# A change to a kernel

A Trainium2 kernel in raw Bass. Each change is traced through the code before it is run; then its result is given, and at the end why.

## The inputs

The reference program's inputs, by name, type and shape:

~~~text
x: float32 [6250, 128]
src: int32 [106250]
dst: int32 [106250]
edge_attr_128: float32 [106250, 128]
edge_weight: float32 [106250]
L0_gnn_W: float32 [128, 128]
L0_gnn_b: float32 [128]
L1_gnn_W1: float32 [128, 128]
L1_gnn_b1: float32 [128]
L1_gnn_W2: float32 [128, 128]
L1_gnn_b2: float32 [128]
L2_gnn_W1: float32 [384, 128]
L2_gnn_b1: float32 [128]
L2_gnn_W2: float32 [128, 128]
L2_gnn_b2: float32 [128]
L2_gnn_W3: float32 [128, 128]
L2_gnn_b3: float32 [128]
L2_gnn_Wd1: float32 [128, 512]
L2_gnn_bd1: float32 [512]
L2_gnn_Wd2: float32 [512, 128]
L2_gnn_bd2: float32 [128]
L2_gnn_g1: float32 [128]
L2_gnn_beta1: float32 [128]
L2_gnn_g2: float32 [128]
L2_gnn_beta2: float32 [128]
L3_gnn_W: float32 [256, 128]
~~~

## The kernel

This version passes the check below. Parts that the changes do not touch are left out, as marked.

~~~python
import concourse.bass as bass
from concourse import mybir
from contextlib import ExitStack
P = 128
N_NODES = 6250
N_EDGES = 106250
BLOCKS = -(-N_NODES // P)
NODES = BLOCKS * P
GROUP = 7
GROUPS = BLOCKS // GROUP
SPAN = GROUP * P
HALF = 8
BATCH = 4
ITERATIONS = -(-N_EDGES // (P * HALF * 2))
CHUNKS = ITERATIONS * HALF * 2
EDGES = CHUNKS * P
CHUNKS_AHEAD = CHUNKS + 2 * HALF
STEPS = CHUNKS // BATCH
WIDE = NODES + P
ROW = P + 1
EPS = 1e-5
TABLES = BATCH
ZERO_PARTS = 10
ZERO_COLS = WIDE * ROW // P // ZERO_PARTS
def gnn_program(nc, x, edge_attr_t, first_dst, dst_t, src_t, weight_t, w0_t, w1, w2, e_w1, e_w2, e_w3,
                e_wd1, e_wd2, w_last, row_vectors, e_b1, e_b2, e_bd1, out):
    f32, bf16, i32, u32 = mybir.dt.float32, mybir.dt.bfloat16, mybir.dt.int32, mybir.dt.uint32
    ALU = mybir.AluOpType
    ACT = mybir.ActivationFunctionType
    AX = mybir.AxisListType
    ds = bass.ds
    with ExitStack() as ctx:
        def sb(name, shape, dt=f32):
            return ctx.enter_context(nc.sbuf_tensor(name, shape, dt))
        def sem(name):
            return ctx.enter_context(nc.semaphore(name))
        def dram(name, shape, dt=f32):
            return nc.dram_tensor(name, shape, dt, kind="Internal").ap()
# ... lines 39 to 46 left out
        X = sb("X", [P, BLOCKS, P])
# ... lines 48 to 51 left out
        wt = sb("wt", [P, CHUNKS])
        first = sb("first", [1, CHUNKS], i32)
        rowI = sb("rowI", [P, CHUNKS], i32)
        dstI = rowI
# ... lines 56 to 63 left out
        WL = sb("WL", [P, 2, P])
# ... lines 65 to 79 left out
        count_row = sb("count_row", [1, WIDE])
        count = sb("count", [P, BLOCKS])
        dinv = sb("dinv", [P, BLOCKS])
        cinv = sb("cinv", [P, BLOCKS])
        space = sb("space", [P, 8 * HALF * P])
        def in_space(at, *shape):
            n = shape[0] * shape[1]
            return space[:, at:at + n].rearrange("p (a b) -> p a b", b=shape[1])
# ... lines 88 to 90 left out
        PQ = in_space(0, GROUP, 2 * P)
        HD = in_space(0, 4, SPAN)
        SG = in_space(0, TABLES, GROUP * ROW)
        S1 = acc[:, 0:GROUP * ROW]
        IX = [sb(f"IX{b}", [P, HALF], i32) for b in range(2)]
        rows3 = [sb(f"rows3{b}", [3, HALF * P], bf16) for b in range(2)]
        OT = [sb(f"OT{b}", [P, BATCH, P]) for b in range(2)]
        ET = [sb(f"ET{b}", [P, BATCH, P]) for b in range(2)]
# ... lines 99 to 103 left out
        R = [sb(f"R{b}", [P, BATCH, ROW]) for b in range(2)]
        RX = [sb(f"RX{b}", [P, BATCH], i32) for b in range(2)]
        stage = sb("stage", [P, SPAN])
        firstF = stage[0:1, 0:CHUNKS]
        A = sb("A", [P, GROUP, P])
        V = sb("V", [P, GROUP, P])
        T = sb("T", [P, GROUP, P])
        TX = sb("TX", [P, GROUP, P])
        XT = sb("XT", [P, SPAN])
        HT = V[:].rearrange("p a b -> p (a b)")
        repeats = HT[:, 0:CHUNKS]
        low_bits, high_bits = XT[:, 0:CHUNKS], HT[:, 0:CHUNKS]
        dstF = TX[:].rearrange("p a b -> p (a b)")[:, 0:CHUNKS]
        stats = [sb(f"stats{n}", [P, GROUP, 6]) for n in range(2)]
        mv = [sb(f"mv{n}", [P, GROUP, 2]) for n in range(2)]
        var = [sb(f"var{n}", [P, GROUP]) for n in range(2)]
        root = [sb(f"root{n}", [P, GROUP]) for n in range(2)]
        rstd = [sb(f"rstd{n}", [P, GROUP]) for n in range(2)]
        rstd_dinv = sb("rstd_dinv", [P, GROUP])
        degree = sb("degree", [P, GROUP])
        per_degree = sb("per_degree", [P, GROUP])
        minus_half = sb("minus_half", [P, GROUP])
        B = sb("B", [P, GROUP, P])
        ps = ctx.enter_context(nc.psum_tensor("ps", [P, 8, 512], f32))
        N_LOADS = 17 + 10
        loaded = sem("loaded")
        made_iota = sem("made_iota")
        dve_step = sem("dve_step")
        setup_bc = sem("setup_bc")
        setup_dloc = sem("setup_dloc")
        setup_tr = sem("setup_tr")
        setup_ev = sem("setup_ev")
        rows_out = sem("rows_out")
        zeroed = sem("zeroed")
        gate = {n: sem(f"gate_{n}") for n in ("pool", "act", "dve", "sp")}
        idx_ready = [[sem(f"idx_ready{k}{b}") for b in range(2)] for k in range(4)]
        gathered = [[sem(f"gathered{k}{b}") for b in range(2)] for k in range(4)]
# ... lines 141 to 151 left out
        count_in = sem("count_in")
        deg_made = sem("deg_made")
        root_made = sem("root_made")
        acc_staged = [sem(f"acc_staged{s}") for s in range(4)]
        product = [sem(f"product{s}") for s in range(5)]
        product_read = [sem(f"product_read{s}") for s in range(5)]
        var_ready = [sem(f"var_ready{s}") for s in range(6)]
        root_ready = [sem(f"root_ready{s}") for s in range(6)]
        t_ready = [sem(f"t_ready{s}") for s in range(5)]
        t_stored = [sem(f"t_stored{s}") for s in range(5)]
# ... lines 162 to 199 left out
        def bank(n, k=1):
            return ps[:, n:n + k, :].rearrange("p a b -> p (a b)")
        def blocks_of(ap, width=P, n=GROUP):
            return ap[:, 0:n * width].rearrange("p (a b) -> p a b", b=width)
        def along(ap, n=P):
            return ap.unsqueeze(2).broadcast_to([ap.shape[0], ap.shape[1], n])
        def over(ap, n):
            return ap.unsqueeze(1).broadcast_to([ap.shape[0], n, ap.shape[1]])
        def acc_group(g):
            return acc[:, ds(g * SPAN, SPAN)]
        def x_group(g):
            return X[:, ds(g * GROUP, GROUP), :]
        def window_starts(eng, kind, c, n):
            _, starts = nc.values_load_multi_w_load_instructions(
                first[0:1, ds(c, n)], engines=[kind], min_val=0, max_val=NODES - 1,
                skip_runtime_bounds_check_because="destinations are node numbers")
            return list(starts)
        class Steps:
            def __init__(self, eng):
                self.eng, self.base, self.k, self.i, self.per = eng, 0, 0, None, 0
            def __call__(self, ins):
                self.go(ins)
                self.wait(0)
            def go(self, ins):
                ins.then_inc(dve_step, 1)
                self.k += 1
            def wait(self, back):
                n = self.base + self.k - back
                self.eng.wait_ge(dve_step, n if self.i is None else self.i * self.per + n)
            def enter(self, i, per, start=0):
                self.base += self.k - start * per
                self.i, self.per, self.k = i, per, 0
                self.start = start
            def leave(self, end):
                assert self.k == self.per, (self.k, self.per)
                self.base += end * self.per
                self.i, self.k = None, 0
        @block.sync
        def _(sp):
            SP = mybir.EngineType.SP
            for tile, source in [
                (dstI[:], dst_t), (first[:], first_dst), (srcI[:, 0:CHUNKS], src_t), (wt[:], weight_t),
                (W0[:], w0_t), (W1[:], w1), (W2[:], w2),
                (EW1[:], e_w1.rearrange("(a p) n -> p a n", p=P)), (EW2[:], e_w2), (EW3[:], e_w3),
# ... lines 244 to 267 left out
            def store_groups(s, table, ready):
                rows = table[0:NODES, :].rearrange("(b p) d -> p b d", p=P)
                with sp.Fori(0, GROUPS) as g:
                    sp.wait_ge(ready, g + 1)
                    sp.dma_start(rows[:, ds(g * GROUP, GROUP), :], T[:]).then_inc(t_stored[s], 16)
            store_groups(0, table1, t_ready[0])
            store_groups(1, table2, t_ready[1])
            def load_rows3(b, c, done):
                sp.dma_start(rows3[b][:], edge_rows3[:, ds(c, HALF), :].rearrange("r c e -> r (c e)")
                             ).then_inc(done, 16)
# ... lines 278 to 292 left out
            def load_edges(i, b):
                c = i * 2 * HALF + b * HALF
                if not (type(i) is int and i == 0):
                    sp.wait_ge(h1_product, i * 4 + (2 * b - 2))
                sp.sem_inc(gate["sp"], 1)
                sp.dma_start(Gw[b].rearrange("p a b -> p (a b)"), edge_attr_t[:, ds(c * P, HALF * P)]
                             ).then_inc(e_loaded[b], 16)
                load_rows3(b, c, e_loaded[b])
                for j, n0 in enumerate(window_starts(sp, SP, c, HALF)):
                    sp.dma_start(Win[b][:, j, :], table_q[ds(n0, P), :]).then_inc(q_loaded[b], 16)
# ... lines 303 to 309 left out
            def load_last(i, b):
                c = i * 2 * HALF + b * HALF
                if not (type(i) is int and i == 0):
                    sp.wait_ge(l_bc, i * 4 + (2 * b - 2))
                load_rows3(b, c, l_rows[b])
                if not (type(i) is int and i == 0):
                    sp.wait_ge(m_product, i * 4 + (2 * b - 2))
                sp.sem_inc(gate["sp"], 1)
                for j, n0 in enumerate(window_starts(sp, SP, c, HALF)):
                    sp.dma_start(Win[b][:, j, :], table_x[ds(n0, P), :]).then_inc(l_win[b], 16)
# ... lines 320 to 326 left out
            def load_sums(g):
                sp.wait_ge(sums_used, g)
                for t in range(TABLES):
                    rows = sums_d[t][0:NODES, :].rearrange("(b p) d -> p b d", p=P)
                    sp.dma_start(SG[:, t, :].rearrange("p (a b) -> p a b", b=ROW),
                                 rows[:, ds(g * GROUP, GROUP), :]).then_inc(sums_in, 16)
# ... lines 333 to 335 left out
            sp.wait_ge(out_stored, 16 * GROUPS)
        @block.gpsimd
        def _(pool):
            nc.gpsimd.iota(iotaI, pattern=[[1, P]], base=0, channel_multiplier=0).then_inc(made_iota, 1)
            nc.gpsimd.iota(iopI[:], pattern=[[0, 1]], base=0, channel_multiplier=1).then_inc(made_iota, 1)
            nc.gpsimd.memset(zeros[:], 0.0).then_inc(made_iota, 1)
            nc.gpsimd.memset(acc[:], 0.0).then_inc(made_iota, 1)
            nc.gpsimd.memset(count_row[:], 0.0).then_inc(made_iota, 1)
            nc.gpsimd.memset(minus_half[:], -0.5).then_inc(made_iota, 1)
            nc.gpsimd.memset(srcI[:, CHUNKS:CHUNKS_AHEAD], 0).then_inc(made_iota, 1)
            pool.wait_ge(made_iota, 7)
            pool.wait_ge(loaded, 16 * N_LOADS)
            def gather_half(k, table, used, i, b):
                pool.wait_ge(idx_ready[k][b], i + 1)
                if used is not None:
                    pool.wait_ge(used[b], i)
                elif not (type(i) is int and i == 0):
                    pool.wait_ge(h1_product, i * 4 + (2 * b - 2))
                pool.sem_inc(gate["pool"], 1)
                for j in range(HALF):
                    pool.indirect_dma_start(
                        G[b][:, j, :], None, table,
                        bass.IndirectOffsetOnAxis(ap=IX[b][:, j:j + 1].bitcast(u32), axis=0),
                    ).then_inc(gathered[k][b], 16)
            def gathers(k, table, used):
                for b in range(2):
                    gather_half(k, table, used, 0, b)
                with pool.Fori(1, ITERATIONS) as i:
                    for b in range(2):
                        gather_half(k, table, used, i, b)
            def rsqrt(s, n, z):
                pool.wait_ge(var_ready[s], n + 1)
                nc.gpsimd.tensor_tensor(rstd[z][:], var[z][:], minus_half[:], ALU.pow).then_inc(root_ready[s], 1)
            gathers(0, x, scaled)
            pool.wait_ge(t_stored[0], 16 * GROUPS)
            gathers(1, table1, summed[1])
            pool.wait_ge(t_stored[1], 16 * GROUPS)
            gathers(2, table2, summed[2])
            pool.wait_ge(acc_staged[2], GROUPS)
            nc.gpsimd.memset(acc[:], 0.0).then_inc(acc_clear, 1)
            pool.wait_ge(pq_stored, 32 * GROUPS)
            gathers(3, table_p, None)
            rsqrt(3, 0, 0)
            def mlp_part(g):
                rsqrt(3, g + 1, 0)
                rsqrt(4, g * 2, 1)
                rsqrt(4, g * 2 + 1, 1)
            with pool.Fori(0, GROUPS - 1) as g:
                mlp_part(g)
            rsqrt(4, 2 * GROUPS - 2, 1)
            rsqrt(4, 2 * GROUPS - 1, 1)
            pool.wait_ge(zeroed, 16 * TABLES * ZERO_PARTS)
            with pool.Fori(0, ITERATIONS * 2) as i:
                for q in range(2):
                    t = i * 2 + q
                    pool.wait_ge(r_ready, t + 1)
                    for j in range(BATCH):
                        pool.wait_ge(scattered[j], t * 16)
                        pool.sem_inc(gate["pool"], 1)
                        pool.indirect_dma_start(
                            sums_d[j],
                            bass.IndirectOffsetOnAxis(ap=RX[q][:, j:j + 1].bitcast(u32), axis=0),
                            R[q][:, j, :], None, compute_op=ALU.add,
                        ).then_inc(scattered[j], 16)
                    pool.sem_inc(r_free, 1)
        @block.scalar
        def _(act):
            act.wait_ge(made_iota, 7)
            act.wait_ge(loaded, 16 * N_LOADS)
            def indices(k, b, i):
                nc.scalar.copy(IX[b][:], srcI[:, ds(i * 2 * HALF + b * HALF, HALF)]).then_inc(idx_ready[k][b], 1)
            def indices_ahead(k):
                for b in range(2):
                    indices(k, b, 0)
                with act.Fori(0, ITERATIONS) as i:
                    for b in range(2):
                        act.wait_ge(gathered[k][b], i * (16 * HALF) + 16 * HALF)
                        act.sem_inc(gate["act"], 1)
                        indices(k, b, i + 1)
            for b in range(2):
                indices(0, b, 0)
            with act.Fori(0, ITERATIONS) as i:
                for b in range(2):
                    act.wait_ge(gathered[0][b], i * (16 * HALF) + 16 * HALF)
                    act.sem_inc(gate["act"], 1)
                    indices(0, b, i + 1)
                    act.wait_ge(summed[0][b], i)
                    act.sem_inc(gate["act"], 1)
                    for j in range(HALF):
                        last = nc.scalar.activation(Gw[b][:, j, :], G[b][:, j, :], ACT.Copy,
                                                    scale=wt[:, ds(i * 2 * HALF + b * HALF + j, 1)])
                    last.then_inc(scaled[b], 1)
            def set_acc(s, g):
                act.wait_ge(turned[s], g + 1)
                act.sem_inc(gate["act"], 1)
                nc.scalar.copy(acc_group(g), bank(2, 2)[:, 0:SPAN]).then_inc(acc_set[s], 1)
            def stage_group(s, g):
                act.wait_ge(product[s], g)
                act.sem_inc(gate["act"], 1)
                nc.scalar.copy(stage[:], acc_group(g)).then_inc(acc_staged[s], 1)
            def group_root(s, g):
                act.wait_ge(var_ready[s], g + 1)
                nc.scalar.activation(root[0][:], var[0][:], ACT.Sqrt).then_inc(root_ready[s], 1)
            def all_added(k):
                for b in range(2):
                    act.wait_ge(added[k][b], ITERATIONS)
            all_added(0)
            stage_group(0, 0)
            stage_group(0, 1)
            group_root(0, 0)
            act.wait_ge(deg_made, 1)
            nc.scalar.activation(dinv[:], dinv[:], ACT.Sqrt).then_inc(root_made, 1)
            set_acc(0, 0)
            with act.Fori(1, GROUPS - 1) as g:
                stage_group(0, g + 1)
                group_root(0, g)
                set_acc(0, g)
            group_root(0, GROUPS - 1)
            set_acc(0, GROUPS - 1)
            for t in range(TABLES):
                parts = sums_d[t].rearrange("n d -> (n d)").rearrange("(a p f) -> a p f", p=P, f=ZERO_COLS)
                for a in range(ZERO_PARTS):
                    act.dma_start(parts[a], zeros[:]).then_inc(zeroed, 16)
            indices_ahead(1)
            all_added(1)
            stage_group(1, 0)
            with act.Fori(0, GROUPS - 1) as g:
                stage_group(1, g + 1)
                set_acc(1, g)
            set_acc(1, GROUPS - 1)
            indices_ahead(2)
            def project(g):
                act.wait_ge(turned[2], g + 1)
                act.wait_ge(pq_product, g)
                nc.scalar.copy(XT[:], bank(2, 2)[:, 0:SPAN]).then_inc(acc_set[2], 1)
                act.wait_ge(pq_product, g + 1)
                act.wait_ge(pq_stored, g * 32)
                nc.scalar.copy(PQ, bank(4, 4)[:, 0:GROUP * 2 * P].rearrange("p (a b) -> p a b", b=2 * P)
                               ).then_inc(pq_ready, 1)
            all_added(2)
            stage_group(2, 0)
            with act.Fori(0, GROUPS - 1) as g:
                stage_group(2, g + 1)
                group_root(2, g)
                project(g)
            group_root(2, GROUPS - 1)
            project(GROUPS - 1)
            def relu_h1(t, par):
                act.wait_ge(h1_product, t + 1)
                if not (type(t) is int and t < 2):
                    act.wait_ge(h2_product, t - 1)
                nc.scalar.activation(H1[par][:].rearrange("p a b -> p (a b)"), bank(2 + par), ACT.Relu,
                                     bias=eb1[:, 0:1]).then_inc(h1_ready, 1)
            def edge_iteration(i):
                for s in range(4):
                    t = i * 4 + s
                    relu_h1(t, s % 2)
                    if s % 2 == 0:
                        act.wait_ge(gathered[3][s // 2], i * (16 * HALF) + 16 * HALF)
                        act.sem_inc(gate["act"], 1)
                        indices(3, s // 2, i + 1)
            for b in range(2):
# ... lines 498 to 501 left out
            def hidden(g):
                act.wait_ge(turned[3], g + 1)
                act.wait_ge(ffn_product, g)
                nc.scalar.copy(XT[:], bank(2, 2)[:, 0:SPAN]).then_inc(acc_set[3], 1)
                for h in range(4):
                    for z in range(2):
                        act.wait_ge(hid_product, g * 8 + (2 * h + z + 1))
                        nc.scalar.activation(HD[:, h, z * (SPAN // 2):(z + 1) * (SPAN // 2)],
                                             bank(4 + z)[:, 0:SPAN // 2], ACT.Relu,
                                             bias=ebd1[:, h:h + 1]).then_inc(hid_ready, 1)
# ... lines 512 to 520 left out
            def weigh(i, q, b, t, par):
                act.wait_ge(m_product, t + 1)
                if not (type(t) is int and t < 2):
                    act.wait_ge(r_product, t - 1)
                act.sem_inc(gate["act"], 1)
                c = i * 2 * HALF + (b * HALF + q * BATCH)
                for j in range(BATCH):
                    nc.scalar.activation(Mw[par][:, j, 0:P], bank(2 + par)[:, j * P:(j + 1) * P], ACT.Copy,
                                         scale=wt[:, ds(c + j, 1)])
                nc.scalar.copy(Mw[par][:, :, P:ROW], wt[:, ds(c, BATCH)].unsqueeze(2)).then_inc(m_ready, 1)
            def evacuate_r(i, q, b, t, par):
                act.wait_ge(r_product, t + 1)
                if not (type(t) is int and t < 1):
                    act.wait_ge(r_free, t)
                act.sem_inc(gate["act"], 1)
                nc.scalar.copy(RX[par][:], rowI[:, ds(i * 2 * HALF + (b * HALF + q * BATCH), BATCH)])
                nc.scalar.copy(R[par][:], bank(4, 2).rearrange("p (a b) -> p a b", b=256)[:, :, 0:ROW]
                               ).then_inc(r_ready, 1)
            def last_iteration(i, start):
                for s in range(4):
                    t = i * 4 + s
                    weigh(i, s % 2, s // 2, t, s % 2)
                    if s == 0:
                        if not start:
                            evacuate_r(i - 1, 1, 1, t - 1, 1)
                    else:
                        evacuate_r(i, (s - 1) % 2, (s - 1) // 2, t - 1, (s - 1) % 2)
            last_iteration(0, True)
            with act.Fori(1, ITERATIONS) as i:
                last_iteration(i, False)
            evacuate_r(ITERATIONS - 1, 1, 1, STEPS - 1, 1)
            def evacuate_last(g):
                act.wait_ge(turned[4], g + 1)
                act.wait_ge(product[4], g)
                nc.scalar.copy(XT[:], bank(2, 2)[:, 0:SPAN])
                nc.scalar.copy(HT[:], bank(4, 2)[:, 0:SPAN]).then_inc(acc_set[4], 1)
            def finish(g):
                group_root(5, g)
                act.wait_ge(t_ready[4], g + 1)
                act.dma_start(out.rearrange("(b p) d -> p b d", p=P)[:, ds(g * GROUP, GROUP), :], A[:]
                              ).then_inc(out_stored, 16)
            evacuate_last(0)
            with act.Fori(0, GROUPS - 1) as g:
                evacuate_last(g + 1)
                finish(g)
            finish(GROUPS - 1)
        @block.vector
        def _(dve):
            DVE = mybir.EngineType.DVE
            step = Steps(dve)
            VB0, VB1, VB2, VB3, VBD2, VG1, VBE1, VG2, VBE2, VB2E = range(10)
            dve.wait_ge(made_iota, 2)
# ... lines 573 to 591 left out
            nc.vector.tensor_copy(dloc[:, 0:CHUNKS], dstI[:])
            nc.vector.tensor_copy(firstF, first[:]).then_inc(setup_dloc, 1)
            dve.wait_ge(setup_dloc, 1)
            dve.wait_ge(setup_bc, 1)
# ... lines 596 to 609 left out
            def make_onehot(k, i, b):
                nc.vector.tensor_tensor(O[b], over(iota[:], HALF),
                                        along(dloc[:, ds(i * 2 * HALF + b * HALF, HALF)]),
                                        ALU.is_equal).then_inc(onehot[k][b], 1)
            def sums(k):
# ... lines 615 to 617 left out
                with dve.Fori(0, ITERATIONS) as i:
                    step.enter(i, per)
                    for b in range(2):
                        c = i * 2 * HALF + b * HALF
                        dve.wait_ge(summed[k][b], i + 1)
                        starts = window_starts(dve, DVE, c, HALF)
                        def add(j):
                            step.go(nc.vector.tensor_tensor(acc[:, ds(starts[j], P)], acc[:, ds(starts[j], P)],
                                                            bank(2 * b, 2)[:, j * P:(j + 1) * P], ALU.add))
                        def add_count(j):
                            step.go(nc.vector.tensor_tensor(count_row[0:1, ds(starts[j], P)],
                                                            count_row[0:1, ds(starts[j], P)],
                                                            bank(4 + 2 * b, 2)[0:1, j * P:(j + 1) * P], ALU.add))
                        for j in range(HALF):
# ... lines 632 to 649 left out
                            if k == 2 and j in (0, 3):
                                dve.sem_inc(eq_made[j // 3], 1)
                        if k == 0:
                            step.wait(0)
                        dve.sem_inc(added[k][b], 1)
                        make_onehot(k, i + 1, b)
                    step.leave(ITERATIONS)
            def statistics(s, source, z=0):
                for j in range(GROUP):
                    last = nc.vector.bn_stats(stats[z][:, j, :], source[:, j, :])
                step(last)
                dve.sem_inc(gate["dve"], 1)
                for j in range(GROUP):
                    last = nc.vector.bn_aggr(mv[z][:, j, :], stats[z][:, j, :])
                step(last)
                nc.vector.tensor_scalar(var[z][:], mv[z][:, :, 1], EPS, None, ALU.add).then_inc(var_ready[s], 1)
            def invert_root(s, g):
                dve.wait_ge(root_ready[s], g + 1)
                step(nc.vector.reciprocal(rstd[0][:], root[0][:]))
            def normalise(to, source, z=0, scale=None):
                scale = rstd[z] if scale is None else scale
                for j in range(GROUP):
                    last = nc.vector.tensor_scalar(to[:, j, :], source[:, j, :], mv[z][:, j, 0:1], scale[:, j:j + 1],
                                                   ALU.subtract, ALU.mult)
                return last
            def scaled_by(to, source, by, g, row):
                for j in range(GROUP):
                    last = nc.vector.scalar_tensor_tensor(to[:, j, :], source[:, j, :],
                                                          by[:, ds(g * GROUP + j, 1)], vec[:, row, :],
                                                          ALU.mult, ALU.add)
                return last
            D = blocks_of(bank(0, 2))
            dve.wait_ge(made_iota, 5)
            sums(0)
            dve.sem_inc(counted, 1)
            def wait_t_free(s, g):
                dve.wait_ge(t_stored[s], g * 16)
                dve.wait_ge(turned[s], g)
            def group0(g, start):
                dve.wait_ge(t_ready[0], g)
                dve.wait_ge(product[0], g + 1)
                nc.vector.scalar_tensor_tensor(A[:], D, 0.0, x_group(g), ALU.max, ALU.add
                                               ).then_inc(product_read[0], 1)
                dve.wait_ge(product_read[0], g + 1)
                statistics(0, A[:])
                invert_root(0, g)
                normalise(x_group(g), A[:])
                if start:
                    dve.wait_ge(count_in, 16)
                    nc.vector.tensor_scalar(dinv[:], count[:], 1.0, None, ALU.add).then_inc(deg_made, 1)
                    nc.vector.reciprocal(cinv[:], count[:])
                    dve.wait_ge(root_made, 1)
                    step(nc.vector.reciprocal(dinv[:], dinv[:]))
                step(nc.vector.tensor_tensor(rstd_dinv[:], rstd[0][:], dinv[:, ds(g * GROUP, GROUP)], ALU.mult))
                wait_t_free(0, g)
                dve.sem_inc(gate["dve"], 1)
                normalise(T[:], A[:], 0, rstd_dinv).then_inc(t_ready[0], 1)
            group0(0, True)
            with dve.Fori(1, GROUPS) as g:
                step.enter(g, 4, 1)
                group0(g, False)
                step.leave(GROUPS)
            dve.wait_ge(acc_set[0], GROUPS)
            sums(1)
            with dve.Fori(0, GROUPS) as g:
                dve.wait_ge(t_ready[1], g)
                dve.wait_ge(product[1], g + 1)
                scaled_by(A[:], D, dinv, g, VB1).then_inc(product_read[1], 1)
                dve.wait_ge(product_read[1], g + 1)
                wait_t_free(1, g)
                nc.vector.scalar_tensor_tensor(T[:], A[:], 0.0, along(dinv[:, ds(g * GROUP, GROUP)]),
                                               ALU.max, ALU.mult).then_inc(t_ready[1], 1)
            dve.wait_ge(acc_set[1], GROUPS)
            sums(2)
            step(nc.vector.tensor_scalar(repeats, repeats, 1.0, None, ALU.min))
            step(nc.vector.tensor_scalar(dstF, srcF[:], -1.0, trash[:, 0:1], ALU.mult, ALU.add))
            step(nc.vector.tensor_tensor(dstF, dstF, repeats, ALU.mult))
            nc.vector.tensor_tensor(rowI[:], dstF, srcF[:], ALU.add).then_inc(row_index, 1)
            with dve.Fori(0, GROUPS) as g:
                step.enter(g, 4)
                dve.wait_ge(t_ready[2], g)
                dve.wait_ge(product[2], g + 1)
                scaled_by(A[:], D, dinv, g, VB2).then_inc(product_read[2], 1)
                dve.wait_ge(product_read[2], g + 1)
                step(nc.vector.tensor_tensor(A[:], A[:], x_group(g), ALU.add))
                statistics(2, A[:])
                invert_root(2, g)
                normalise(x_group(g), A[:])
                dve.wait_ge(turned[2], g)
                dve.sem_inc(gate["dve"], 1)
                normalise(T[:], A[:]).then_inc(t_ready[2], 1)
                step.leave(GROUPS)
            dve.wait_ge(acc_clear, 1)
            def spread(t, par):
                dve.wait_ge(e_positions, t + 1)
                if not (type(t) is int and t < 2):
                    dve.wait_ge(h1_product, t - 1)
                nc.vector.tensor_scalar(OT[par][:].rearrange("p a b -> p (a b)"), bank(par), iop[:, 0:1], None,
                                        ALU.is_equal).then_inc(ot_made, 1)
            def edge_onehot(i, b, t):
                if not (type(t) is int and t < 4):
                    dve.wait_ge(e_summed, t - 2)
                nc.vector.tensor_tensor(O[b][:], over(iota[:], HALF),
                                        along(dloc[:, ds(i * 2 * HALF + b * HALF, HALF)]),
                                        ALU.is_equal).then_inc(o_made, 1)
            def max_h2(t, par):
                dve.wait_ge(h2_product, t + 1)
                if not (type(t) is int and t < 2):
                    dve.wait_ge(e_summed, t - 1)
                nc.vector.tensor_tensor(H2[par][:], blocks_of(bank(4), P, BATCH), over(minus_b2[:], BATCH),
                                        ALU.max).then_inc(h2_ready, 1)
            def edge_adds(i, s, t):
                dve.wait_ge(e_summed, t + 1)
                starts = window_starts(dve, DVE, i * 2 * HALF + s * BATCH, BATCH)
                for j, n0 in enumerate(starts):
                    step.wait(0)
                    step.go(nc.vector.tensor_tensor(acc[:, ds(n0, P)], acc[:, ds(n0, P)],
                                                    bank(5 + s % 2)[:, j * P:(j + 1) * P], ALU.add))
                    yield
                step.wait(0)
                dve.sem_inc(e_added, 1)
            def edge_iteration(i, start, end):
                for s in range(4):
# ... lines 773 to 792 left out
            with dve.Fori(1, ITERATIONS - 1) as i:
                step.enter(i, 4 * BATCH, 1)
                edge_iteration(i, False, False)
                step.leave(ITERATIONS - 1)
# ... lines 797 to 801 left out
            MLP = blocks_of(bank(6, 2))
            def before_mlp(g):
                dve.wait_ge(product[3], g + 1)
                scaled_by(A[:], D, cinv, g, VB3).then_inc(product_read[3], 1)
                dve.wait_ge(product_read[3], g + 1)
                step(nc.vector.tensor_tensor(A[:], A[:], x_group(g), ALU.add))
                statistics(3, A[:])
            def mlp_input(g):
                dve.wait_ge(root_ready[3], g + 1)
                dve.sem_inc(gate["dve"], 1)
                step(normalise(A[:], A[:]))
                step(nc.vector.tensor_tensor(A[:], A[:], over(vec[:, VG1, :], GROUP), ALU.mult))
                dve.wait_ge(turned[3], g)
                nc.vector.tensor_tensor(V[:], A[:], over(vec[:, VBE1, :], GROUP), ALU.add).then_inc(v_ready, 1)
                dve.wait_ge(v_ready, g + 1)
            def behind_mlp(g):
                dve.wait_ge(ffn_product, g + 1)
                statistics(4, MLP, 1)
            def layer_end(g):
                dve.wait_ge(root_ready[4], g * 2 + 1)
                dve.sem_inc(gate["dve"], 1)
                normalise(B[:], MLP, 1).then_inc(ffn_read, 1)
                dve.wait_ge(ffn_read, g + 1)
# ... lines 825 to 827 left out
                statistics(4, B[:], 1)
                dve.wait_ge(root_ready[4], g * 2 + 2)
                dve.wait_ge(t_stored[3], g * 16)
                dve.sem_inc(gate["dve"], 1)
                normalise(x_group(g), B[:], 1)
                normalise(T[:], B[:], 1).then_inc(t_ready[3], 1)
# ... lines 834 to 836 left out
            with dve.Fori(0, GROUPS - 1) as g:
                step.enter(g, 3 + 2 + 2 + 5)
                before_mlp(g + 1)
                behind_mlp(g)
# ... lines 841 to 845 left out
            def last_spread(i, s, t, par):
                dve.wait_ge(l_bc, t + 1)
                if not (type(t) is int and t < 2):
                    dve.wait_ge(m_product, t - 1)
                nc.vector.tensor_scalar(OT[par][:].rearrange("p a b -> p (a b)"), bank(6 * par), iop[:, 0:1], None,
                                        ALU.is_equal).then_inc(l_ot, 1)
                if not (type(t) is int and t < 2):
                    dve.wait_ge(r_product, t - 1)
                nc.vector.tensor_tensor(ET[par][:], blocks_of(bank(6 * par + 1), P, BATCH),
                                        along(srcF[:, ds(i * 2 * HALF + s * BATCH, BATCH)]), ALU.is_equal
                                        ).then_inc(l_eq, 1)
# ... lines 857 to 861 left out
            def mean_rows(g):
                dve.wait_ge(sums_in, g * (16 * TABLES) + 16 * TABLES)
                nc.vector.tensor_reduce(S1, SG.rearrange("p t n -> p n t"), axis=AX.X, op=ALU.add
                                        ).then_inc(sums_used, 1)
                dve.wait_ge(sums_used, g + 1)
                S1v = S1.rearrange("p (a b) -> p a b", b=ROW)
                step(nc.vector.tensor_scalar(degree[:], S1v[:, :, P], 1e-6, None, ALU.add))
                step(nc.vector.reciprocal(per_degree[:], degree[:]))
                dve.wait_ge(turned[4], g)
                dve.sem_inc(gate["dve"], 1)
                nc.vector.tensor_copy(T[:], x_group(g))
                nc.vector.tensor_tensor(TX[:], S1v[:, :, 0:P], along(per_degree[:]), ALU.mult).then_inc(tx_ready, 1)
                dve.wait_ge(tx_ready, g + 1)
            def result(g):
                dve.wait_ge(product[4], g + 1)
                dve.wait_ge(out_stored, g * 16)
                nc.vector.tensor_tensor(A[:], D, x_group(g), ALU.add).then_inc(product_read[4], 1)
                dve.wait_ge(product_read[4], g + 1)
                statistics(5, A[:])
                invert_root(5, g)
                dve.sem_inc(gate["dve"], 1)
                normalise(A[:], A[:]).then_inc(t_ready[4], 1)
            mean_rows(0)
            with dve.Fori(0, GROUPS - 1) as g:
                step.enter(g, 2 + 3)
                mean_rows(g + 1)
                result(g)
                step.leave(GROUPS - 1)
            result(GROUPS - 1)
        @block.tensor
        def _(pe):
            mm = nc.tensor.matmul
            pe.wait_ge(setup_dloc, 1)
            half_c = CHUNKS // 2
            for z in range(2):
                last = mm(bank(z)[:, 0:half_c], ones[0:1, :], firstF[0:1, z * half_c:(z + 1) * half_c],
                          start=True, stop=True)
            last.then_inc(setup_bc, 1)
            pe.wait_ge(setup_dloc, 2)
# ... lines 901 to 931 left out
            def dense(s, weight, g):
                pe.wait_ge(acc_staged[s], g + 1)
                pe.wait_ge(product_read[s], g)
                for j in range(GROUP):
                    if s == 0:
                        mm(bank(0, 2)[:, j * P:(j + 1) * P], ones[0:1, :], vec[0:1, 0, :], start=True, stop=False)
                    last = mm(bank(0, 2)[:, j * P:(j + 1) * P], stage[:, j * P:(j + 1) * P], weight[:],
                              start=(s != 0), stop=True)
                last.then_inc(product[s], 1)
            def turn(s, tile, ready, n, at=2):
                for j in range(GROUP):
                    last = nc.tensor.transpose(bank(at, 2)[:, j * P:(j + 1) * P], tile[:, j, :], ident[:])
                return last
            def skewed(s, weight, tail):
                dense(s, weight, 0)
                with pe.Fori(0, GROUPS - 1) as g:
                    dense(s, weight, g + 1)
                    tail(g)
                tail(GROUPS - 1)
            def tail_t(s):
                def tail(g):
                    pe.wait_ge(t_ready[s], g + 1)
                    pe.wait_ge(acc_set[s], g)
                    turn(s, T, None, g).then_inc(turned[s], 1)
                return tail
            def tail_pq(g):
                tail_t(2)(g)
                pe.wait_ge(acc_set[2], g + 1)
                pe.wait_ge(pq_ready, g)
                for j in range(GROUP):
                    last = mm(bank(4, 4)[:, j * 256:(j + 1) * 256], XT[:, j * P:(j + 1) * P],
                              EW1[:, 1:3, :].rearrange("p a b -> p (a b)"), start=True, stop=True)
                last.then_inc(pq_product, 1)
# ... lines 965 to 971 left out
            def spread_positions(i, b, q, t, par):
                pe.wait_ge(e_loaded[b], i * 32 + 32)
                if not (type(t) is int and t < 2):
                    pe.wait_ge(ot_made, t - 1)
                mm(bank(par), pick_dst[:], rows3[b][:, q * 512:(q + 1) * 512], start=True, stop=True
                   ).then_inc(e_positions, 1)
            def first_product(i, b, q, t, par):
                pe.wait_ge(ot_made, t + 1)
                pe.wait_ge(gathered[3][b], i * (16 * HALF) + 16 * HALF)
                pe.wait_ge(q_loaded[b], i * (16 * HALF) + 16 * HALF)
                if not (type(t) is int and t < 2):
                    pe.wait_ge(h1_ready, t - 1)
                for j in range(BATCH):
                    to = bank(2 + par)[:, j * P:(j + 1) * P]
                    mm(to, G[b][:, q * BATCH + j, :], ident[:], start=True, stop=False, is_transpose=True)
                    mm(to, EW1[:, 0, :], Gw[b][:, q * BATCH + j, :], start=False, stop=False)
                    last = mm(to, Win[b][:, q * BATCH + j, :], OT[par][:, j, :], start=False, stop=True)
                last.then_inc(h1_product, 1)
            def second_product(t, par):
                pe.wait_ge(h1_ready, t + 1)
                if not (type(t) is int and t < 1):
                    pe.wait_ge(h2_ready, t)
                for j in range(BATCH):
                    to = bank(4)[:, j * P:(j + 1) * P]
                    last = mm(to, H1[par][:, j, :], EW2[:], start=True, stop=True)
                last.then_inc(h2_product, 1)
            def window_sums(i, b, q, t, par):
                pe.wait_ge(h2_ready, t + 1)
                pe.wait_ge(o_made, i * 2 + (b + 1))
                if not (type(t) is int and t < 2):
                    pe.wait_ge(e_added, t - 1)
                for j in range(BATCH):
                    last = mm(bank(5 + par)[:, j * P:(j + 1) * P], H2[par][:, j, :], O[b][:, q * BATCH + j, :],
                              start=True, stop=True)
                last.then_inc(e_summed, 1)
# ... lines 1007 to 1052 left out
            def last_bc(i, b, q, t):
                pe.wait_ge(l_rows[b], i * 16 + 16)
                if not (type(t) is int and t < 2):
                    pe.wait_ge(l_eq, t - 1)
                mm(bank(6 * q), pick_dst[:], rows3[b][:, q * 512:(q + 1) * 512], start=True, stop=True)
                mm(bank(6 * q + 1), pick_src[:], rows3[b][:, q * 512:(q + 1) * 512], start=True, stop=True
                   ).then_inc(l_bc, 1)
            def last_rows(i, b, q, t, par):
                pe.wait_ge(l_ot, t + 1)
                pe.wait_ge(l_win[b], i * (16 * HALF) + 16 * HALF)
                if not (type(t) is int and t < 2):
                    pe.wait_ge(m_ready, t - 1)
                for j in range(BATCH):
                    last = mm(bank(2 + par)[:, j * P:(j + 1) * P], OT[par][:, j, :], Win[b][:, q * BATCH + j, :],
                              start=True, stop=True)
                last.then_inc(m_product, 1)
            def last_merge(t, par):
                pe.wait_ge(m_ready, t + 1)
                pe.wait_ge(l_eq, t + 1)
                if not (type(t) is int and t < 1):
                    pe.wait_ge(r_ready, t)
                for j in range(BATCH):
                    last = mm(bank(4, 2)[:, j * 256:j * 256 + ROW], ET[par][:, j, :], Mw[par][:, j, :],
                              start=True, stop=True)
                last.then_inc(r_product, 1)
            def last_iteration(i, start, end):
                for s in range(4):
                    t = i * 4 + s
                    if s < 3:
                        last_bc(i, (s + 1) // 2, (s + 1) % 2, t + 1)
                    elif not end:
                        last_bc(i + 1, 0, 0, t + 1)
                    last_rows(i, s // 2, s % 2, t, s % 2)
                    if not (start and s == 0):
                        last_merge(t - 1, (s + 1) % 2)
# ... lines 1088 to 1093 left out
            def turn_last(g):
                pe.wait_ge(tx_ready, g + 1)
                pe.wait_ge(acc_set[4], g)
                for j in range(GROUP):
                    nc.tensor.transpose(bank(2, 2)[:, j * P:(j + 1) * P], T[:, j, :], ident[:])
                    last = nc.tensor.transpose(bank(4, 2)[:, j * P:(j + 1) * P], TX[:, j, :], ident[:])
                last.then_inc(turned[4], 1)
# ... lines 1101 to 1109 left out
def kernel(**inputs):
# ... lines 1111 to 1138 left out
    for name, value in arrays.items():
        feeds[f"in_{name}"] = np.ascontiguousarray(value)
        args.append(nc.dram_tensor(f"in_{name}", value.shape, mybir.dt.from_np(value.dtype),
                                   kind="ExternalInput").ap())
    args.append(nc.dram_tensor("out_x", (NODES, P), mybir.dt.float32, kind="ExternalOutput").ap())
# ... lines 1144 to 1147 left out
~~~

## The check

Each version is built for the chip and then run in the instruction-level simulator with its race detector on. The run must end, and the outputs must be finite and agree with the reference within bounds. A version can fail by a data race, a semaphore race, a deadlock, NaN or inf, wrong values, a read of memory that it has not written, or a refusal by the build. The simulator fills memory that was never written with NaN and refuses most reads of bytes that still belong to an earlier tile.

## Change 1, to the kernel above

~~~diff
--- before.py
+++ after.py
@@ -117,12 +117,11 @@
         stats = [sb(f"stats{n}", [P, GROUP, 6]) for n in range(2)]
         mv = [sb(f"mv{n}", [P, GROUP, 2]) for n in range(2)]
         var = [sb(f"var{n}", [P, GROUP]) for n in range(2)]
-        root = [sb(f"root{n}", [P, GROUP]) for n in range(2)]
         rstd = [sb(f"rstd{n}", [P, GROUP]) for n in range(2)]
         rstd_dinv = sb("rstd_dinv", [P, GROUP])
         degree = sb("degree", [P, GROUP])
         per_degree = sb("per_degree", [P, GROUP])
-        minus_half = sb("minus_half", [P, GROUP])
+        minus_half = sb("minus_half", [P, BLOCKS])
         B = sb("B", [P, GROUP, P])
         ps = ctx.enter_context(nc.psum_tensor("ps", [P, 8, 512], f32))
         N_LOADS = 17 + 10
@@ -365,12 +364,20 @@
                         gather_half(k, table, used, i, b)
             def rsqrt(s, n, z):
                 pool.wait_ge(var_ready[s], n + 1)
-                nc.gpsimd.tensor_tensor(rstd[z][:], var[z][:], minus_half[:], ALU.pow).then_inc(root_ready[s], 1)
+                nc.gpsimd.tensor_tensor(rstd[z][:], var[z][:], minus_half[:, 0:GROUP], ALU.pow).then_inc(root_ready[s], 1)
+            def rsqrts(s, first):
+                with pool.Fori(first, GROUPS) as g:
+                    rsqrt(s, g, 0)
             gathers(0, x, scaled)
+            rsqrt(0, 0, 0)
+            pool.wait_ge(deg_made, 1)
+            nc.gpsimd.tensor_tensor(dinv[:], dinv[:], minus_half[:], ALU.pow).then_inc(root_made, 1)
+            rsqrts(0, 1)
             pool.wait_ge(t_stored[0], 16 * GROUPS)
             gathers(1, table1, summed[1])
             pool.wait_ge(t_stored[1], 16 * GROUPS)
             gathers(2, table2, summed[2])
+            rsqrts(2, 0)
             pool.wait_ge(acc_staged[2], GROUPS)
             nc.gpsimd.memset(acc[:], 0.0).then_inc(acc_clear, 1)
             pool.wait_ge(pq_stored, 32 * GROUPS)
@@ -398,6 +405,7 @@
                             R[q][:, j, :], None, compute_op=ALU.add,
                         ).then_inc(scattered[j], 16)
                     pool.sem_inc(r_free, 1)
+            rsqrts(5, 0)
         @block.scalar
         def _(act):
             act.wait_ge(made_iota, 7)
@@ -433,24 +441,16 @@
                 act.wait_ge(product[s], g)
                 act.sem_inc(gate["act"], 1)
                 nc.scalar.copy(stage[:], acc_group(g)).then_inc(acc_staged[s], 1)
-            def group_root(s, g):
-                act.wait_ge(var_ready[s], g + 1)
-                nc.scalar.activation(root[0][:], var[0][:], ACT.Sqrt).then_inc(root_ready[s], 1)
             def all_added(k):
                 for b in range(2):
                     act.wait_ge(added[k][b], ITERATIONS)
             all_added(0)
             stage_group(0, 0)
             stage_group(0, 1)
-            group_root(0, 0)
-            act.wait_ge(deg_made, 1)
-            nc.scalar.activation(dinv[:], dinv[:], ACT.Sqrt).then_inc(root_made, 1)
             set_acc(0, 0)
             with act.Fori(1, GROUPS - 1) as g:
                 stage_group(0, g + 1)
-                group_root(0, g)
                 set_acc(0, g)
-            group_root(0, GROUPS - 1)
             set_acc(0, GROUPS - 1)
             for t in range(TABLES):
                 parts = sums_d[t].rearrange("n d -> (n d)").rearrange("(a p f) -> a p f", p=P, f=ZERO_COLS)
@@ -476,9 +476,7 @@
             stage_group(2, 0)
             with act.Fori(0, GROUPS - 1) as g:
                 stage_group(2, g + 1)
-                group_root(2, g)
                 project(g)
-            group_root(2, GROUPS - 1)
             project(GROUPS - 1)
             def relu_h1(t, par):
                 act.wait_ge(h1_product, t + 1)
@@ -555,7 +553,6 @@
                 nc.scalar.copy(XT[:], bank(2, 2)[:, 0:SPAN])
                 nc.scalar.copy(HT[:], bank(4, 2)[:, 0:SPAN]).then_inc(acc_set[4], 1)
             def finish(g):
-                group_root(5, g)
                 act.wait_ge(t_ready[4], g + 1)
                 act.dma_start(out.rearrange("(b p) d -> p b d", p=P)[:, ds(g * GROUP, GROUP), :], A[:]
                               ).then_inc(out_stored, 16)
@@ -663,9 +660,9 @@
                     last = nc.vector.bn_aggr(mv[z][:, j, :], stats[z][:, j, :])
                 step(last)
                 nc.vector.tensor_scalar(var[z][:], mv[z][:, :, 1], EPS, None, ALU.add).then_inc(var_ready[s], 1)
-            def invert_root(s, g):
+            def root_of(s, g):
                 dve.wait_ge(root_ready[s], g + 1)
-                step(nc.vector.reciprocal(rstd[0][:], root[0][:]))
+                dve.sem_inc(gate["dve"], 1)
             def normalise(to, source, z=0, scale=None):
                 scale = rstd[z] if scale is None else scale
                 for j in range(GROUP):
@@ -692,21 +689,20 @@
                                                ).then_inc(product_read[0], 1)
                 dve.wait_ge(product_read[0], g + 1)
                 statistics(0, A[:])
-                invert_root(0, g)
+                root_of(0, g)
                 normalise(x_group(g), A[:])
                 if start:
                     dve.wait_ge(count_in, 16)
                     nc.vector.tensor_scalar(dinv[:], count[:], 1.0, None, ALU.add).then_inc(deg_made, 1)
                     nc.vector.reciprocal(cinv[:], count[:])
                     dve.wait_ge(root_made, 1)
-                    step(nc.vector.reciprocal(dinv[:], dinv[:]))
                 step(nc.vector.tensor_tensor(rstd_dinv[:], rstd[0][:], dinv[:, ds(g * GROUP, GROUP)], ALU.mult))
                 wait_t_free(0, g)
                 dve.sem_inc(gate["dve"], 1)
                 normalise(T[:], A[:], 0, rstd_dinv).then_inc(t_ready[0], 1)
             group0(0, True)
             with dve.Fori(1, GROUPS) as g:
-                step.enter(g, 4, 1)
+                step.enter(g, 3)
                 group0(g, False)
                 step.leave(GROUPS)
             dve.wait_ge(acc_set[0], GROUPS)
@@ -726,14 +722,14 @@
             step(nc.vector.tensor_tensor(dstF, dstF, repeats, ALU.mult))
             nc.vector.tensor_tensor(rowI[:], dstF, srcF[:], ALU.add).then_inc(row_index, 1)
             with dve.Fori(0, GROUPS) as g:
-                step.enter(g, 4)
+                step.enter(g, 3)
                 dve.wait_ge(t_ready[2], g)
                 dve.wait_ge(product[2], g + 1)
                 scaled_by(A[:], D, dinv, g, VB2).then_inc(product_read[2], 1)
                 dve.wait_ge(product_read[2], g + 1)
                 step(nc.vector.tensor_tensor(A[:], A[:], x_group(g), ALU.add))
                 statistics(2, A[:])
-                invert_root(2, g)
+                root_of(2, g)
                 normalise(x_group(g), A[:])
                 dve.wait_ge(turned[2], g)
                 dve.sem_inc(gate["dve"], 1)
@@ -878,12 +874,11 @@
                 nc.vector.tensor_tensor(A[:], D, x_group(g), ALU.add).then_inc(product_read[4], 1)
                 dve.wait_ge(product_read[4], g + 1)
                 statistics(5, A[:])
-                invert_root(5, g)
-                dve.sem_inc(gate["dve"], 1)
+                root_of(5, g)
                 normalise(A[:], A[:]).then_inc(t_ready[4], 1)
             mean_rows(0)
             with dve.Fori(0, GROUPS - 1) as g:
-                step.enter(g, 2 + 3)
+                step.enter(g, 2 + 2)
                 mean_rows(g + 1)
                 result(g)
                 step.leave(GROUPS - 1)
~~~

### Trace

1. The hunks in order.
- Buffers: `root` is removed and `minus_half` grows from `[P, GROUP]` to `[P, BLOCKS]`.
- Pool `rsqrt`: it now reads `minus_half[:, 0:GROUP]`. `rsqrts(s, first)` is a new loop.
- Pool sequence: after `gathers(0, ...)` come `rsqrt(0, 0, 0)`, a wait on `deg_made`, an in-place power on `dinv` that increments `root_made`, and `rsqrts(0, 1)`. `rsqrts(2, 0)` follows `gathers(2, ...)`, and `rsqrts(5, 0)` ends the stream.
- Scalar: `group_root` and all its calls go, with the Sqrt of `dinv` and its wait on `deg_made`.
- Vector: `invert_root` becomes `root_of`, a wait on `root_ready[s]` plus a gate increment, with no counted step. The reciprocal of `dinv` goes.
- Step counts: `step.enter(g, 4, 1)` becomes `step.enter(g, 3)`. The stage 2 loop goes from `step.enter(g, 4)` to `step.enter(g, 3)`. The last loop goes from `2 + 3` to `2 + 2`.

2. Shapes and legality. `BLOCKS` is ceil(6250 / 128) = 49, so `GROUPS` is 7. `dinv` is `[P, BLOCKS]`, which matches the new `minus_half`. The memset `nc.gpsimd.memset(minus_half[:], -0.5)` covers all 49 columns, and Pool waits for `made_iota` at 7 before any use. Space grows by 42 * 4 = 168 bytes for each partition and falls by 2 * 28 = 56, so the net is 112 bytes. `var`, `rstd`, `dinv` and `minus_half` are all SBUF tensors, so the Trainium skill's PSUM page, which bars GpSimd from PSUM, is respected. The power operation has the same form as the existing `rsqrt` calls. This closes.

3. Does any printed code still read `root`? The writer was `group_root` and the reader `invert_root`, and both are gone. The parameter `first` of `rsqrts` hides the tensor `first` only inside that function, which does not use the tensor. This closes.

4. Can the Pool order deadlock in group 0? Pool first finishes `gathers(0, x, scaled)`. That needs indices from Scalar and `scaled`, both produced in Scalar's first loop. Vector then runs `group0(0, True)`. `statistics(0, A[:])` ends with `var_ready[0]` at 1, and `rsqrt(0, 0, 0)` raises `root_ready[0]` to 1. `root_of(0, 0)` passes at 1. Vector writes `dinv[:]` with `.then_inc(deg_made, 1)`. Pool waits for `deg_made` at 1, raises to the power -0.5 and increments `root_made`. Vector waits for `root_made` at 1 before the `rstd_dinv` product. No cycle appears here.

5. Is `dinv` safe in that exchange? The writer is the Vector `tensor_scalar`, then Pool rewrites it after the completion increment. The next Vector instruction between them, `nc.vector.reciprocal(cinv[:], count[:])`, does not touch `dinv`. The first reader of the result is `step(nc.vector.tensor_tensor(rstd_dinv[:], rstd[0][:], dinv[...], ALU.mult))`, directly behind `dve.wait_ge(root_made, 1)`. The value is (count + 1) to the power -0.5, equal to the old square root followed by reciprocal. This closes.

6. Is `rstd[0]` safe across groups? Pool rewrites it for group 1 after `var_ready[0]` reaches 2. That increment belongs to group 1's `statistics`, and `group0(1, False)` opens with `dve.wait_ge(t_ready[0], g)`, which waits for the last normalise of group 0. That instruction follows the other reader, `normalise(x_group(g), A[:])`, in Vector's strict FIFO. `var[0]` is rewritten by Vector only after `root_ready[0]` was met for the previous group, so Pool's read is complete. This closes.

7. Does the count of steps for one trip agree with `per`? In `group0(g, False)`, `statistics` makes two calls of `step`, `root_of` makes none, and the `rstd_dinv` product makes one. That is 3, so `assert self.k == self.per` in `leave` holds. In stage 2 the addition is one and `statistics` two, giving 3. In the last loop `mean_rows` gives 2 and `result` gives 2, giving 4. All three `per` values agree, and no build assertion fires from them.

8. Does the dropped third argument of `enter` matter? The definition is `def enter(self, i, per, start=0)` with `self.base += self.k - start * per`. A wait inside the loop asks for `self.i * self.per + n`, where `n = self.base + self.k - back`. The group 0 loop is `with dve.Fori(1, GROUPS) as g:`, so its first `i` is 1.
Let C be the number of increments of `dve_step` made before the loop.
- Old form: base became C - 4. At g = 1 after the first step the wait was 1 * 4 + C - 4 + 1 = C + 1, which equals the increments made.
- New form: `start` is 0, so base becomes C. At g = 1 after the first step the wait is 1 * 3 + C + 1 = C + 4, while only C + 1 increments have been made.

9. Can anything else supply the missing three? In the printed lines `dve_step` is incremented only in `Steps.go`, which attaches to Vector instructions issued through `step`. The wait sits in the Vector stream itself, in `__call__`, as `self.go(ins)` followed by `self.wait(0)`. No later Vector instruction can issue until it is met. Part of `sums` is left out, but it precedes this point and uses the same counter object. Were C tracked correctly before the loop, as `group0(0, True)` needs for exact waits, the excess is exactly 3.

10. Which instruction is it? At g = 1, `t_ready[0]` at 1 comes from group 0 and `product[0]` at 2 from `dense(0, weight, 1)`, whose input `stage_group(0, 1)` was staged. The residual write to `A` completes, then the seven `bn_stats` run with `step(last)`. The value reaches C + 1 and the wait wants C + 4. Vector stops there for ever.

11. What do the others do? Pool sits in `rsqrts(0, 1)` at `pool.wait_ge(var_ready[0], 2)`. The tensor engine's tail waits for `t_ready[0]` at 2. Scalar waits for `turned[0]` at 2 in `set_acc(0, 1)`. SP waits for `t_ready[0]` at 2 in `store_groups`. None of them can raise `dve_step`.

12. Remaining places, briefly. The stage 2 loop and the last loop run from 0, so leaving `start` at 0 is right there. `rsqrts(2, 0)` sits before Pool's wait on `acc_staged[2]`. Vector's stage 2 loop does not depend on `acc_clear` until after it ends, so no new cycle arises. In `rsqrts(5, 0)` the seven trips match the seven calls of `result`. With the removal of `group_root(5, g)`, Scalar's `finish` still waits for `t_ready[4]`.

13. Weighing. The exchanges between Pool and Vector close on `var_ready`, `root_ready`, `deg_made` and `root_made`. One fault remains: `step.enter(g, 3)` over a loop starting at 1 makes every wait of that loop too high by 3. It is met on the first counted step of group 1, on every schedule, and no race was found before it. The forecast is a hang.

Verdict before the run: it deadlocks (chance of passing: 2 in 100).

### Result

The version deadlocked.

~~~text
DeadlockException: Deadlock detected!
simulate(): machine quiescent with 6 timeline(s) still parked — deadlock:
  Core 0: DVE waits for an instruction of its own.
  The program has branches, so an instruction said to be still to come may never run.
  Core 0: DVE is stuck at I-2643 (EventSemaphore, just before kernel.py:660): dve_step (Sem102) is 1675 and must be >= 1678. DVE I-2637 (BNStats, kernel.py:656) adds 1 on each pass of its loop, and DVE is stuck in that loop at I-2643; 132 more instructions would add to it.
  Core 0: PE is stuck at I-4757 (EventSemaphore, just before kernel.py:938): t_ready0 (Sem187) is 1 and must be >= 2. DVE I-2719 (TensorScalarPtr, kernel.py:669) would add 1, but comes 35 instructions after I-2643, where DVE is stuck.
  Core 0: SP is stuck at I-5886 (FusedRegOps, just before kernel.py:271): t_ready0 (Sem187) is 1 and must be >= 2. DVE I-2719 (TensorScalarPtr, kernel.py:669) would add 1, but comes 35 instructions after I-2643, where DVE is stuck.
  Core 0: ACT is stuck at I-1574 (EventSemaphore, just before kernel.py:439): turned0 (Sem197) is 1 and must be >= 2. PE I-4764 (Matmult, kernel.py:938) adds 1 on each pass of its loop, and PE is stuck in that loop at I-4757; 1 more instruction would add to it.
  Core 0: PL is stuck at I-917 (TensorTensor, kernel.py:367): var_ready0 (Sem175) is 1 and must be >= 2. DVE I-2654 (TensorScalarPtr, kernel.py:662) would add 1, but comes 9 instructions after I-2643, where DVE is stuck.
~~~

## Trying a fix

Steps 8 to 10 found this. DVE is stuck at I-2643 on `dve_step`, at 1675 where 1678 is required: C + 1 against C + 4, with C = 1674. The repair must give `enter` its start of 1 again with `per` kept at 3; the other changed loops start at 0.

~~~diff
--- before.py
+++ after.py
@@ -703,5 +703,5 @@
             group0(0, True)
             with dve.Fori(1, GROUPS) as g:
-                step.enter(g, 3)
+                step.enter(g, 3, 1)
                 group0(g, False)
                 step.leave(GROUPS)
~~~

The base becomes C - 3, so the first wait at g = 1 asks for C + 1, and `leave` adds 21 for a total of C + 18, which is six trips of three. Nothing is allocated or reordered. The remaining risk is a fault the hang hid in the stage 2 or stage 5 exchange over `rstd[0]`; there `t_ready` and `out_stored` order the old reads before the next `var_ready`, so a pass is likely. Chance of passing: 91 in 100.

The patched version passed the check.

The run confirms that the waits of the group 0 loop can now be met and that the rest of the change, the stage 2 and stage 5 exchanges included, passes the check; the patched version was not run on a chip. The patch cures the fault. It adds no order, gives up no overlap, and keeps the move of the roots to Pool and the count of 3.

## Why change 1 failed

A wait inside a counted loop asks for `self.i * self.per + n`, so the base must be lowered by `start * per` when the first index is not 0. The rule comes from the code of `Steps`. Before the change, `step.enter(g, 4, 1)` protected these lines. A chip would be harmed too: the semaphore cannot reach the value, so Vector would hang (not run). The Trainium skill's page on hangs names unsatisfiable semaphore waits as a usual cause.

The trace in hindsight. Step 8 decided it, with step 9 excluding any other supplier, and step 11's four stalled engines match the message. Step 6 has one slip: it says the last normalise "follows the other reader", as if that normalise read `rstd[0]`. It reads `rstd_dinv`. The readers of `rstd[0]` are `normalise(x_group(g), A[:])` and the `rstd_dinv` product, and both are issued before it. Step 4 has a smaller slip: the first indices come from the two `indices(0, b, 0)` calls before Scalar's first loop, not from inside it; nothing rests on this. Step 9 left open what `sums` adds to `dve_step`; the exact gap of 3 and the pass of the patched version show the count before the loop was right. Step 12 found no new cycle after group 0, and the patched version ran to its end.

To carry over. When a change alters the per-trip step count handed to a helper that turns a loop index into a semaphore value, evaluate the first wait at the loop's real first index, and check that the start argument survived as well as the count.
